# A change to a kernel

A Trainium2 kernel in raw Bass. Each change is traced through the code before it is run; then its result is given, and at the end why.

## The inputs

From the reference program:

~~~python
kernel_name = 'mk_perceiver_d1_seqx_r2_14e91f'
~~~

The reference program's inputs, by name, type and shape:

~~~text
x: float32 [1, 256, 512]
ctx_1024: float32 [1, 25088, 512]
L0_xattn_wi: float32 [512, 64]
L0_xattn_Wo: float32 [1024, 512]
L0_xattn_bo: float32 [512]
L0_attn_qK: float32 [512, 512]
L0_attn_qV: float32 [512, 512]
L0_attn_kK: float32 [512, 512]
L0_attn_kV: float32 [512, 512]
L0_attn_vK: float32 [512, 512]
L0_attn_vV: float32 [512, 512]
L0_attn_pK: float32 [512, 512]
L0_attn_pV: float32 [512, 512]
L0_attn_fK: float32 [2048, 512]
L0_attn_fV: float32 [2048, 512]
L0_ffn_w12: float32 [8, 2048, 512]
L0_ffn_w3: float32 [8, 512, 1024]
L0_ffn_gate_w: float32 [8, 512]
~~~

## The kernel

This version passes the check below. Parts that the changes do not touch are left out, as marked.

~~~python
from contextlib import ExitStack
import concourse.bass as bass
from concourse import mybir
F32 = mybir.dt.float32
F32R = mybir.dt.float32r
ALU = mybir.AluOpType
ACT = mybir.ActivationFunctionType
AX = mybir.AxisListType
P = 128
EPS = 1e-5
BIG = 3.0e38
def perceiver_layer(nc, x, ctxT, wi, Wo, bo, qKT, qV, kKT, kV, vKT, vV, pKT, pV, fKT, fV, w12T, w3T, gateT, out):
    T, C = x.shape
    S = ctxT.shape[1]
    DH = wi.shape[1]
# ... lines 16 to 19 left out
    ST = T // P
    KC = C // P
# ... lines 22 to 25 left out
    HEADS = 16
    D = C // HEADS
    HPC = P // D
# ... lines 29 to 34 left out
    SLOTS = 12
    CAP = P
    assert HALF0 == 256 and STEPS % 2 == 0 and ST == 2 and KC == 4 and 2 * DH == P
    PSCALE = float(C) ** -0.5
    HSCALE = float(D) ** -0.5
    XSCALE = float(DH) ** -0.5
    with ExitStack() as ctx:
        def sb(name, shape, dt=F32):
            return ctx.enter_context(nc.sbuf_tensor(name, shape, dt))
        def sem(name):
            return ctx.enter_context(nc.semaphore(name))
        bank = [ctx.enter_context(nc.psum_tensor(f"bank{i}", [P, 512], F32))[:] for i in range(4)]
        score_banks = ctx.enter_context(nc.psum_tensor("score_banks", [P, 4, 512], F32))
# ... lines 48 to 51 left out
        arena = sb("arena", [P, SLOTS + 2, UNIT])
        ctx_buf = arena[:, SLOTS - 2:SLOTS + 2, :].rearrange("p (b h) (k t) -> p b (h k) t", b=2, t=STEP)
        w_split = sb("w_split", [P, 4, 2, UNIT // 2], F32R)
        xg = sb("xg", [P, 2, KC, 2 * P], F32R)
        hidT = sb("hidT", [P, 2, HT, P], F32R)
        probs_at = here()
        probs = sb("probs", [P, ST, STEP])
        probsT_at = here()
        probsT = sb("probsT", [P, 4, 512])
        kv = sb("kv", [P, 2, HALF])
# ... lines 62 to 64 left out
        q_hi = hidT[:, 0, 0:2, :].rearrange("p a t -> p (a t)")
        q_lo = hidT[:, 1, 0:2, :].rearrange("p a t -> p (a t)")
        q_full = sb("q_full", [P, T])
        o_acc = sb("o_acc", [P, T])
        wi_sb = sb("wi_sb", [P, KC, DH])
        xres = sb("xres", [P, ST, C])
        hln = sb("hln", [P, ST, C])
        hT = sb("hT", [P, KC, T])
        ident = sb("ident", [P, P])
        ones = sb("ones", [P, P])
        fold = sb("fold", [P, P])
        causal = sb("causal", [P, 2, P])
        diag = sb("diag", [P, ST, P])
        gate_sb = sb("gate_sb", [P, KC, E])
        earlier = sb("earlier", [P, P])
        slot_id = sb("slot_id", [P, P])
        flag = sb("flag", [P, 1], mybir.dt.int32)
        h0 = kv[:]
        small = sb("small", [P, 512])
        small_used = [0]
        def over(name, at, shape):
            return nc.alloc_sbuf_tensor_at(name, shape, F32R, offset=at)
        def tiny(n):
# ... lines 88 to 106 left out
        h_max, h_bias, h_sum = (tiny(2 * 16).rearrange("p (r s c) -> p r s c", r=4, s=2) for _ in range(3))
        h_rsum = tiny(2 * 16).rearrange("p (r s c) -> p r s c", r=4, s=2)
# ... lines 109 to 121 left out
        both = tiny(ST)
# ... lines 123 to 125 left out
        val_sb = {m: arena[:, unit_slot[m + "V"], :].rearrange("p (k n) -> p k n", k=NT) for m in "kqvp"}
        FK_SLOTS, FV_SLOTS = (8, 9, 0, 1), (2, 3, 4, 5)
        wo_sb = arena[:, 8:10, :].rearrange("p a (g n) -> p (a g) n", n=C)
        wo_sum, wo_dup, bo_row = arena[:, 7, 0:C], arena[:, 7, C:2 * C], arena[0:1, 7, 2 * C:3 * C]
        ctx_flat = arena[:, SLOTS - 2:SLOTS + 2, :].rearrange("p a n -> p (a n)")
        E_sb = {m: ctx_flat[:, 1024 * i:1024 * (i + 1)].rearrange("p (s n) -> p s n", s=ST) for i, m in enumerate("kqvp")}
        ET_sb = {m: ctx_flat[:, 4096 + 1024 * (i % 3):4096 + 1024 * (i % 3 + 1)].rearrange("p (n t) -> p n t", t=T)
                 for i, m in enumerate("kqvp")}
# ... lines 134 to 143 stand in the diff
        sil = ctx_flat[:, 6144:7168].rearrange("p (b t) -> p b t", t=T)
        sel = over("sel", probs_at, [P, ST, E, CAP])[:]
        selT = over("selT", probsT_at, [P, 2, ST, P])[:]
        sel_now = over("sel_now", probsT_at + 2048, [P, ST, 2, CAP])[:]
        row_hi = over("row_hi", arena_at + 4 * SLOTS * UNIT, [P, ST, C])[:]
        row_lo = over("row_lo", arena_at + 4 * (SLOTS * UNIT + ST * C), [P, ST, C])[:]
        sil_g = arena[:, SLOTS + 1, 0:1024].rearrange("p (a n) -> p a n", a=2)
        hid_rows = arena[:, SLOTS + 1, 1024:2048].rearrange("p (a n) -> p a n", a=2)
        y_hi = over("y_hi", probsT_at + 4096, [P, C])[:]
        y_lo = over("y_lo", probsT_at + 6144, [P, C])[:]
        route_split = sb("route_split", [P, ST, E, 2], F32R)
# ... lines 155 to 162 left out
        memset_done, ident_done, ones_done, fold_done, causal_done, ids_done = (
            sem(n) for n in ("memset_done", "ident_done", "ones_done", "fold_done", "causal_done", "ids_done"))
# ... lines 165 to 171 left out
        def ev(name):
            if name not in events:
                events[name] = sem(name)
            return events[name]
        def nth(m, st):
            return ST * "kqvp".index(m) + st + 1
        TURNS = ["xT", "hT", "oT", "fT", "eT"]
# ... lines 179 to 194 left out
        def _(sp):
# ... lines 196 to 221 left out
            for i, (used, n) in enumerate((("key_scores", nth("v", 1)), ("k_out_ready", 1), ("q_out_ready", 1), ("v_out_ready", ST))):
# ... lines 223 to 228 left out
            for i, (used, n) in enumerate((("key_scores", nth("p", 1)), ("p_out_ready", ST), ("f_scores", 8), ("f_scores", 8))):
# ... lines 230 to 248 left out
        def _(pool):
            pool.memset(ident[:], 0.0).then_inc(memset_done, 1)
            pool.memset(fold[:], 0.0).then_inc(memset_done, 1)
            pool.memset(causal[:], 0.0).then_inc(memset_done, 1)
            pool.memset(ones[:], 1.0).then_inc(ones_done, 1)
            pool.memset(eps_col, EPS).then_inc(ones_done, 1)
            pool.wait_ge(memset_done, 3)
            pool.affine_select(out=ident[:], in_=ident[:], compare_op=ALU.not_equal, fill=1.0, base=0,
                               pattern=[[-1, P]], channel_multiplier=1).then_inc(ident_done, 1)
            for n, off in enumerate((0, DH, -DH)):
                if n:
                    pool.wait_ge(fold_done, n)
                pool.affine_select(out=fold[:], in_=fold[:], compare_op=ALU.not_equal, fill=1.0, base=off,
                                   pattern=[[-1, P]], channel_multiplier=1).then_inc(fold_done, 1)
            pool.affine_select(out=causal[:, 1, :], in_=causal[:, 1, :], compare_op=ALU.is_ge, fill=-1.0e30, base=0,
                               pattern=[[-1, P]], channel_multiplier=1).then_inc(causal_done, 1)
            pool.memset(earlier[:], 1.0).then_inc(memset_done, 1)
            pool.wait_ge(memset_done, 4)
            pool.affine_select(out=earlier[:], in_=earlier[:], compare_op=ALU.is_ge, fill=0.0, base=-1,
                               pattern=[[1, P]], channel_multiplier=-1).then_inc(ids_done, 1)
            pool.iota(slot_id[:], [[1, P]], base=0, channel_multiplier=0,
                      allow_small_or_imprecise_dtypes=True).then_inc(ids_done, 1)
            for e in range(E):
                pool.memset(expert_id[:, e:e + 1], float(e)).then_inc(ids_done, 1)
            for n, (unit, src) in enumerate((("kK", kKT), ("qK", qKT), ("vK", vKT), ("kV", kV), ("qV", qV), ("vV", vV), ("pK", pKT))):
                if n == 1:
                    pool.wait_ge(wo_in, 16)
                    pool.tensor_tensor(wo_sb[:, 0:4, :], wo_sb[:, 0:4, :], wo_sb[:, 4:8, :], ALU.add).then_inc(ev("wo_summed"), 1)
                    pool.wait_ge(ev("wo_summed"), 1)
                    pool.tensor_tensor(wo_sb[:, 0:2, :], wo_sb[:, 0:2, :], wo_sb[:, 2:4, :], ALU.add).then_inc(ev("wo_summed"), 1)
                    pool.wait_ge(ev("wo_summed"), 2)
                    pool.tensor_tensor(wo_sum, wo_sb[:, 0, :], wo_sb[:, 1, :], ALU.add).then_inc(ev("wo_summed"), 1)
# ... lines 281 to 289 left out
        def _(pe):
# ... lines 291 to 296 left out
            def scores(s, st, half):
# ... lines 298 to 300 left out
                for h in range(2):
                    o = score_banks[:, 2 * st + h, 0:half]
# ... lines 303 to 305 left out
            def turn(slot, blocks):
                for c, block_in in enumerate(blocks):
                    last = pe.transpose(turn_bank[slot][:, c * P:(c + 1) * P], block_in, ident[:])
                last.then_inc(turned, 1)
            def step(s, b, first=False, next_half=HALF):
# ... lines 311 to 334 left out
                def spread_fade():
                    pe.wait_ge(diag_ready, 2 * s)
                    pe.wait_ge(o_added, s)
                    pe.matmul(of_bank[:, T:2 * T], ones[:], diag[:].rearrange("p s q -> p (s q)"), start=True, stop=True)
                def pv(g):
# ... lines 340 to 351 left out
                    for h in range(2):
                        last = pe.matmul(of_bank[DH * h:DH * (h + 1), 0:T], v_rows[:, g, DH * h:DH * (h + 1)],
                                         probsT[:, g, h * T:(h + 1) * T], start=(g == 0), stop=(g == nt - 1))
# ... lines 355 to 367 left out
            def turn_rows(src, banks, name=None, tiles=range(ST)):
                for st in tiles:
                    if name:
                        pe.wait_ge(ev("ln_done"), normed(name, st))
                    for k in range(KC):
                        last = pe.transpose(banks[st][:, k * P:(k + 1) * P], src[:, st, k * P:(k + 1) * P], ident[:])
                    last.then_inc(ev("rows_turned"), 1)
            SB = [score_banks[:, i, :] for i in range(4)]
# ... lines 376 to 379 left out
            turn_rows(hln, SB, "x")
            pe.wait_ge(ev("hT_done"), 2 * (TURNS.index("xT") + 1))
            for k in range(KC):
                for h in range(2):
                    last = pe.matmul(turn_bank[0][DH * h:DH * (h + 1), 0:T], wi_sb[:, k, :], hT[:, k, :],
# ... lines 385 to 402 left out
                pe.matmul(SB[2 + st], ones[0:1, :], bo_row, start=True, stop=False)
                pe.matmul(SB[2 + st], q_full[0:DH, st * P:(st + 1) * P], wo_dup[0:DH, :], start=False,
                          stop=True).then_inc(ev("xattn_ready"), 1)
            pe.wait_ge(o_added, LAST + 1)
            for st in range(ST):
                pe.matmul(SB[st], o_acc[:, st * P:(st + 1) * P], wo_dup, start=True, stop=True).then_inc(ev("xattn_ready"), 1)
            def attn_arrived(unit):
# ... lines 410 to 416 stand in the diff
            def turn_key_probs(m, st, bk):
                for n in range(NT):
                    last = pe.transpose(bk[:, n * P:(n + 1) * P], E_sb[m][:, st, n * P:(n + 1) * P], ident[:])
                last.then_inc(ev("key_turned"), 1)
            T6, T7 = bank[2], bank[3]
            B = SB + [bank[0], bank[1]]
            turn_rows(hln, [T6, T7], "h", [0])
            def scores_of(m, st):
                if st == 0:
                    attn_arrived(m + "K")
                i = 2 * "kqv".index(m) + st
                key_scores(m, st, B[i])
            def turns_of(m, st, free=None):
# ... lines 430 to 435 left out
                turn_key_probs(m, st, (T6, T7)[st])
            def features_out(m, banks):
# ... lines 438 to 440 left out
                for c in range(KC):
                    for n in range(NT):
                        last = pe.matmul(banks[c // 2][:, (c % 2) * T:(c % 2 + 1) * T], val_sb[m][:, n, c * P:(c + 1) * P],
# ... lines 444 to 446 left out
            turn_rows(hln, [T6, T7], "h", [1])
# ... lines 448 to 456 left out
            features_out("k", B[0:2])
            turns_of("v", 0, nth("q", 0))
            turns_of("v", 1, nth("q", 1))
            features_out("q", B[2:4])
            attn_arrived("vV")
            for st in range(ST):
                pe.wait_ge(ev("key_probsT"), nth("v", st))
                for n in range(NT):
# ... lines 465 to 521 stand in the diff
            turns_of("p", 0)
            attn_arrived("pV")
            for st in range(ST):
                if st:
                    turns_of("p", st)
                pe.wait_ge(ev("key_probsT"), nth("p", st))
                for n in range(NT):
                    last = pe.matmul(B[2 + st], ET_sb["p"][:, n, st * P:(st + 1) * P], val_sb["p"][:, n, :],
                                     start=(n == 0), stop=(n == NT - 1))
                last.then_inc(ev("p_out_ready"), 1)
            turn_rows(hln, [T6, T7], "f", [0])
            FB = [SB, bank]
            def f_scores(st, n4):
                if n4 == 0:
                    pe.wait_ge(ev("hT_done"), ST * TURNS.index("fT") + st + 1)
                for k in range(KC):
                    last = pe.matmul(FB[st][n4], hT[:, k, st * P:(st + 1) * P],
                                     arena[:, FK_SLOTS[k], 512 * n4:512 * (n4 + 1)], start=(k == 0), stop=(k == KC - 1))
                last.then_inc(ev("f_scores"), 1)
            def f_turn(st):
                for n in range(NFT):
                    if n % 4 == 0:
                        pe.wait_ge(ev("f_exp"), 4 * st + n // 4 + 1)
                    last = pe.transpose(FB[st][n // 4][:, (n % 4) * P:(n % 4 + 1) * P], fE[:, st, n * P:(n + 1) * P], ident[:])
# ... lines 546 to 558 left out
            turn_rows(hln, [T6, T7], "f", [1])
# ... lines 560 to 569 left out
            turn_rows(hln, [T6, T7], "e")
            pe.wait_ge(ev("hT_done"), 2 * (TURNS.index("eT") + 1))
            pe.wait_ge(gate_in, 16)
            for st in range(ST):
                for k in range(KC):
                    last = pe.matmul(T6[:, st * E:(st + 1) * E], hT[:, k, st * P:(st + 1) * P], gate_sb[:, k, :],
# ... lines 576 to 579 left out
            counts = T6[:, ST * E:(2 * ST + 1) * E].rearrange("p (s e) -> p s e", e=E)
# ... lines 581 to 585 left out
            def dense_expert(e, b):
# ... lines 587 to 590 left out
                def hidden(j):
# ... lines 592 to 594 left out
                    for part in range(2):
                        col = 1024 * (j // 4) + 512 * part + (j % 4) * P
                        for k in range(KC):
                            last = pe.matmul(SB[j % 4][:, part * T:(part + 1) * T], w12[:, k, col:col + P], hT[:, k, :],
# ... lines 599 to 615 left out
            def gather(e):
                for k in range(KC):
                    for part, rows in enumerate((row_hi, row_lo)):
                        for st in range(ST):
                            last = pe.matmul(SB[2 * part + k // 2][:, (k % 2) * 2 * CAP:(k % 2 + 1) * 2 * CAP],
                                             rows[:, st, k * P:(k + 1) * P],
# ... lines 622 to 624 left out
            def turn_sel(e):
                pe.wait_ge(ev("sel_staged"), e + 2)
                for j in range(2):
                    for st in range(ST):
                        pe.transpose(SB[0][:, (ST * j + st) * P:(ST * j + st + 1) * P], sel_now[:, st, j, :].bitcast(F32), ident[:])
# ... lines 630 to 639 left out
            def sparse_expert(e, b, first=False, last_one=False):
# ... lines 641 to 645 left out
                x_hi, x_lo = (xg[:, part, :, b * CAP:(b + 1) * CAP] for part in range(2))
                for i in range(2 * KC):
# ... lines 648 to 650 left out
                    for n, (lhs, part) in enumerate(((x_hi, 0), (x_hi, 1), (x_lo, 0))):
                        for h in range(2):
                            last = pe.matmul(SB[2 * half + h], lhs[:, k, :], w[:, part, 512 * h:512 * (h + 1)],
                                             start=(k == 0 and n == 0), stop=(k == KC - 1 and n == 2))
                    last.then_inc(part_used, 1)
                def turn_hidden(half):
# ... lines 657 to 659 left out
                    for c in range(4):
                        last = pe.transpose(turn_b[:, c * P:(c + 1) * P], hid_rows[:, half, c * P:(c + 1) * P], ident[:])
# ... lines 662 to 675 left out
                for i in range(2 * KC, 12):
# ... lines 677 to 680 left out
                    for jj in range(2):
                        j = 2 * (i - 8) + jj
                        for n, (a, part) in enumerate(((0, 0), (0, 1), (1, 0))):
                            last = pe.matmul(y_b, hidT[:, a, j, :], w[:, part, jj, :], start=(j == 0 and n == 0),
# ... lines 685 to 707 left out
        def _(act):
            def k_high(s, half):
                for h in range(2):
                    rows = slice(DH * h, DH * (h + 1))
                    act.activation(k_split[rows, h, 0:half], kp_bank[rows, 0:half], ACT.Copy).then_inc(k_hi_done, 1)
            def k_copy(half):
                act.activation(k_full[:, 0:half], kp_bank[:, 0:half], ACT.Copy).then_inc(k_full_done, 1)
            def turn_out(slot, dst, n):
                act.activation(dst, turn_bank[slot][:, 0:n], ACT.Copy).then_inc(turn_out_act, 1)
            def step(s, b, first=False, next_half=HALF):
# ... lines 718 to 725 left out
                for st in range(ST):
                    act.wait_ge(max_ready, 2 * s + st + 1)
                    act.activation(probs[:, st, 0:2 * half].rearrange("p (h n) -> p h n", h=2),
                                   score_banks[:, 2 * st:2 * st + 2, 0:half], ACT.Exp, bias=neg_max[b][:, st:st + 1],
                                   accum_out=row_sum[:, st:st + 1]).then_inc(probs_ready, 1)
                if not first:
                    act.wait_ge(delta_ready, s)
                    act.activation(fade, neg_delta, ACT.Exp).then_inc(fade_ready, 1)
# ... lines 734 to 738 left out
                turn_out(slot, probsT[:, 1, :], 512)
                if nt == 4:
                    act.wait_ge(turned, u + 5)
                    turn_out(slot, probsT[:, 3, :], 512)
            def layer_norm_std(name, st):
                act.wait_ge(ev("ln_var"), normed(name, st))
                act.activation(std[:, st:st + 1], mv[:, st, 1:2], ACT.Sqrt, bias=eps_col).then_inc(ev("ln_std"), 1)
            def hT_out(name, banks, tiles=range(ST)):
                for st in tiles:
                    act.wait_ge(ev("rows_turned"), ST * TURNS.index(name) + st + 1)
                    act.activation(hT[:, :, st * P:(st + 1) * P], banks[st].rearrange("p (k t) -> p k t", k=KC),
                                   ACT.Copy).then_inc(ev("hT_done"), 1)
            SB = [score_banks[:, i, :] for i in range(4)]
            T6, T7 = bank[2], bank[3]
            B = SB + [bank[0][:], bank[1][:]]
# ... lines 754 to 759 left out
            hT_out("xT", SB)
            act.wait_ge(ev("q_ready"), 1)
            act.activation(q_hi, turn_bank[0][:, 0:T], ACT.Copy, scale=XSCALE).then_inc(ev("q_high"), 1)
            act.activation(q_full[:], turn_bank[0][:, 0:T], ACT.Copy).then_inc(ev("q_split"), 1)
# ... lines 764 to 769 left out
            for st in range(ST):
                layer_norm_std("x1", st)
                layer_norm_std("h", st)
                hT_out("hT", (T6, T7), [st])
            def high(e, b, i):
# ... lines 775 to 779 left out
                act.activation(w_split[:, i % 4, 0, :], raw, ACT.Copy).then_inc(part_high, 1)
            def soft_exp(m, st, src):
                act.wait_ge(ev("key_bias"), nth(m, st))
                act.activation(E_sb[m][:, st, :], src, ACT.Exp, bias=p_bias[m][:, st:st + 1], scale=PSCALE,
                               accum_out=p_sum[m][:, st:st + 1]).then_inc(ev("key_exp"), 1)
            def probsT_out(m, st):
                act.wait_ge(ev("key_turned"), nth(m, st))
                act.activation(ET_sb[m][:, :, st * P:(st + 1) * P], (T6, T7)[st][:].rearrange("p (n t) -> p n t", n=NT),
                               ACT.Copy).then_inc(ev("key_probsT"), 1)
            soft_exp("k", 0, B[0])
            soft_exp("k", 1, B[1])
            probsT_out("k", 0)
            soft_exp("q", 0, B[2])
            probsT_out("k", 1)
            soft_exp("q", 1, B[3])
            probsT_out("q", 0)
            soft_exp("v", 0, B[4])
            probsT_out("q", 1)
            soft_exp("v", 1, B[5])
            act.wait_ge(ev("k_out_ready"), 1)
            act.activation(kh[:, 0:2, :].rearrange("p c t -> p (c t)"), B[0], ACT.Copy).then_inc(ev("kh_done"), 1)
            probsT_out("v", 0)
# ... lines 802 to 826 stand in the diff
            probsT_out("p", 1)
            for st in range(ST):
                layer_norm_std("f", st)
            hT_out("fT", (T6, T7))
            fb = (SB, [b[:] for b in bank])
            for st in range(ST):
                act.wait_ge(ev("f_bias"), st + 1)
                for n4 in range(4):
                    act.activation(fE[:, st, n4 * 512:(n4 + 1) * 512], fb[st][n4], ACT.Exp, bias=p_bias["f"][:, st:st + 1],
                                   scale=PSCALE, accum_out=f_part[:, st, n4:n4 + 1]).then_inc(ev("f_exp"), 1)
# ... lines 837 to 839 left out
                for n4 in range(0, 4, 2):
# ... lines 841 to 843 left out
                    act.activation(fET[:, st, 4 * n4:4 * n4 + 4, :].rearrange("p n t -> p (n t)"), fb[st][n4], ACT.Copy).then_inc(ev("f_probsT"), 1)
            for st in range(ST):
                layer_norm_std("e", st)
            hT_out("eT", (T6, T7))
            for st in range(ST):
                act.wait_ge(ev("ln_done"), normed("e", st))
                act.wait_ge(ev("f_out_ready"), ST)
                act.activation(row_hi[:, st, :], hln[:, st, :], ACT.Copy).then_inc(ev("rows_high"), 1)
            act.wait_ge(ev("gap_ready"), 1)
            act.activation(second, gap, ACT.Exp).then_inc(ev("second_ready"), 1)
            def dense_expert(e):
                for j in range(HT):
# ... lines 856 to 859 left out
                    act.activation(sil[:, j % 4, :], SB[j % 4][:, 0:T], ACT.Silu).then_inc(silu_ready, 1)
            turn_b, y_b = bank[0], bank[1]
            def gathered_high(e):
                act.wait_ge(ev("gathered"), e + 2)
                act.activation(xg[:, 0].rearrange("p k t -> p (k t)"), score_banks[:, 0:2, :].rearrange("p a n -> p (a n)"),
                               ACT.Copy).then_inc(ev("xg_high"), 2)
            def sparse_expert(e, b, last_one=False):
# ... lines 867 to 869 left out
                def hidden_high(half):
                    act.wait_ge(ev("hid_turned"), 2 * e + half + 1)
                    act.activation(hidT[:, 0, 4 * half:4 * half + 4, :].rearrange("p j t -> p (j t)"), turn_b,
                                   ACT.Copy).then_inc(ev("hidT_high"), 1)
                if b == 0:
# ... lines 875 to 877 left out
                    act.activation(sel_now, sel[:, :, bass.ds(e, 2), :].bitcast(F32), ACT.Copy).then_inc(ev("sel_staged"), 2)
# ... lines 879 to 886 left out
                if b == 0:
                    act.wait_ge(ev("sel_turned"), e + 2)
                    act.activation(selT.rearrange("p e s t -> p (e s t)"), SB[0], ACT.Copy).then_inc(ev("selT_out"), 2)
# ... lines 890 to 896 left out
                act.activation(y_hi, y_b, ACT.Copy, scale=place_weight[:, b:b + 1]).then_inc(ev("y_high"), 1)
# ... lines 898 to 913 left out
        def _(dve):
            dve_steps = ev("dve_steps")
            count = [0]
            def then(ins):
                count[0] += 1
                ins.then_inc(dve_steps, 1)
                dve.wait_ge(dve_steps, count[0])
            def layer_norm(name, src, st, dst=hln):
                n = normed(name, st)
                then(dve.bn_stats(stats[st], src[:, st, :]))
                dve.bn_aggr(mv[:, st, :], stats[st]).then_inc(ev("ln_var"), 1)
                dve.wait_ge(ev("ln_std"), n)
                then(dve.reciprocal(rstd[:, st:st + 1], std[:, st:st + 1]))
                dve.tensor_scalar(dst[:, st, :], src[:, st, :], mv[:, st, 0:1], rstd[:, st:st + 1],
                                  ALU.subtract, ALU.mult).then_inc(ev("ln_done"), 1)
            def k_low(h, s, half):
                rows, other = slice(DH * h, DH * (h + 1)), slice(DH * (1 - h), DH * (2 - h))
                dve.wait_ge(k_hi_done, 2 * s + h + 1)
                dve.tensor_tensor(k_split[other, h, 0:half], k_full[rows, 0:half], k_split[rows, h, 0:half].bitcast(F32),
                                  ALU.subtract).then_inc(k_lo_done, 1)
            def turn_out(slot, dst):
                dve.tensor_copy(dst, turn_bank[slot][:]).then_inc(turn_out_dve, 1)
            def maxima(s, b, half, first=False):
                for st in range(ST):
                    dve.wait_ge(scores_ready, 2 * s + st + 1)
                    tile_max = (neg_max[b] if first else neg_chunk)[:, st:st + 1]
                    dve.tensor_reduce(tile_max, score_banks[:, 2 * st:2 * st + 2, 0:half], AX.XY, ALU.max,
# ... lines 941 to 945 left out
            def fade_diagonal(s):
                dve.wait_ge(fade_ready, s)
                for st in range(ST):
                    dve.tensor_scalar(diag[:, st, :], ident[:], fade[:, st:st + 1], None, ALU.mult).then_inc(diag_ready, 1)
            def step(s, b, first=False, next_half=HALF):
# ... lines 951 to 955 left out
                turn_out((slot + 1) % 2, probsT[:, 0, :])
                if next_half:
                    k_low(0, s + 1, next_half)
                if nt == 4:
                    dve.wait_ge(turned, u + 4)
                    turn_out((slot + 1) % 2, probsT[:, 2, :])
# ... lines 962 to 966 left out
                else:
                    dve.wait_ge(denom_done, s)
                    dve.tensor_tensor(denom, denom, fade, ALU.mult).then_inc(denom_scaled, 1)
                    dve.wait_ge(denom_scaled, s)
                    dve.tensor_tensor(denom, denom, row_sum, ALU.add).then_inc(denom_done, 1)
# ... lines 972 to 976 left out
                if first:
                    dve.tensor_copy(o_acc[:], of_bank[:, 0:T]).then_inc(o_added, 1)
                else:
                    dve.wait_ge(o_added, s)
                    dve.tensor_tensor(o_acc[:], o_acc[:], of_bank[:, T:2 * T], ALU.mult).then_inc(o_faded, 1)
                    dve.wait_ge(o_faded, s)
                    dve.tensor_tensor(o_acc[:], o_acc[:], of_bank[:, 0:T], ALU.add).then_inc(o_added, 1)
                if next_half:
                    fade_diagonal(s + 1)
            SB = [score_banks[:, i, :] for i in range(4)]
            T6, T7 = bank[2], bank[3]
            B = SB + [bank[0][:], bank[1][:]]
# ... lines 989 to 995 left out
            dve.scalar_tensor_tensor(out=q_lo, in0=turn_bank[0][:, 0:T], scalar=XSCALE, in1=q_hi.bitcast(F32),
                                     op0=ALU.mult, op1=ALU.subtract).then_inc(ev("q_split"), 1)
# ... lines 998 to 1007 left out
            then(dve.reciprocal(rdenom, denom))
            for st in range(ST):
                dve.wait_ge(ev("xattn_ready"), st + 1)
                then(dve.tensor_tensor(xres[:, st, :], xres[:, st, :], SB[2 + st], ALU.add))
            for st in range(ST):
                dve.wait_ge(ev("xattn_ready"), ST + st + 1)
                then(dve.scalar_tensor_tensor(out=xres[:, st, :], in0=SB[st], scalar=rdenom[:, st:st + 1], in1=xres[:, st, :],
                                              op0=ALU.mult, op1=ALU.add))
# ... lines 1016 to 1022 left out
            def soft_max(m, st, src):
                dve.wait_ge(ev("key_scores"), nth(m, st))
                then(dve.tensor_reduce(p_max[m][:, st:st + 1], src, AX.X, ALU.max))
                dve.tensor_scalar(p_bias[m][:, st:st + 1], p_max[m][:, st:st + 1], -PSCALE, None, ALU.mult).then_inc(ev("key_bias"), 1)
            def soft_norm(m, st):
                dve.wait_ge(ev("key_exp"), nth(m, st))
                then(dve.reciprocal(p_rsum[m][:, st:st + 1], p_sum[m][:, st:st + 1]))
                if m in "kq":
                    dve.tensor_scalar(E_sb[m][:, st, :], E_sb[m][:, st, :], p_rsum[m][:, st:st + 1], None, ALU.mult).then_inc(ev("key_normed"), 1)
            todo = [(m, st) for m in "kqv" for st in range(ST)]
            for i, (m, st) in enumerate(todo):
                soft_max(m, st, B[i])
                if i:
                    soft_norm(*todo[i - 1])
            soft_norm("v", 1)
            dve.wait_ge(ev("k_out_ready"), 1)
            dve.tensor_copy(kh[:, 2:4, :].rearrange("p c t -> p (c t)"), B[1]).then_inc(ev("kh_done"), 1)
            dve.wait_ge(ev("q_out_ready"), 1)
            dve.tensor_copy(qh[:, 2:4, :].rearrange("p c t -> p (c t)"), B[3]).then_inc(ev("qh_done"), 1)
# ... lines 1042 to 1084 stand in the diff
                soft_norm("p", st)
            for st in range(ST):
                dve.wait_ge(ev("p_out_ready"), st + 1)
                then(dve.scalar_tensor_tensor(out=h0[:, st, :], in0=B[2 + st], scalar=p_rsum["p"][:, st:st + 1],
                                              in1=h0[:, st, :], op0=ALU.mult, op1=ALU.add))
                layer_norm("f", h0, st)
            for st in range(ST):
                then(dve.tensor_tensor(xres[:, st, :], xres[:, st, :], h0[:, st, :], ALU.add))
            fb = (SB, [b[:] for b in bank])
            def f_maximum(st, n4):
                dve.wait_ge(ev("f_scores"), 4 * st + n4 + 1)
                then(dve.tensor_reduce(f_max[:, st, n4:n4 + 1], fb[st][n4], AX.X, ALU.max))
                if n4 == 3:
                    then(dve.tensor_reduce(p_max["f"][:, st:st + 1], f_max[:, st, :], AX.X, ALU.max))
                    dve.tensor_scalar(p_bias["f"][:, st:st + 1], p_max["f"][:, st:st + 1], -PSCALE, None, ALU.mult).then_inc(ev("f_bias"), 1)
            def feed_forward_sum(st):
                dve.wait_ge(ev("f_exp"), 4 * st + 4)
                then(dve.tensor_reduce(p_sum["f"][:, st:st + 1], f_part[:, st, :], AX.X, ALU.add))
                then(dve.reciprocal(p_rsum["f"][:, st:st + 1], p_sum["f"][:, st:st + 1]))
# ... lines 1104 to 1108 left out
            def feed_forward_out(st):
                dve.wait_ge(ev("f_out_ready"), st + 1)
                then(dve.scalar_tensor_tensor(out=xres[:, st, :], in0=fb[0][st], scalar=p_rsum["f"][:, st:st + 1],
                                              in1=xres[:, st, :], op0=ALU.mult, op1=ALU.add))
# ... lines 1113 to 1122 left out
            for i in range(4):
                then(low_part(0, 0, i))
# ... lines 1125 to 1129 left out
            dve.tensor_copy(logits, T6[:, 0:ST * E].rearrange("p (s e) -> p s e", s=ST)).then_inc(ev("logits_taken"), 1)
            dve.wait_ge(ev("logits_taken"), 1)
            ids = expert_id.unsqueeze(1).broadcast_to([P, ST, E])
            def wide(col):
                return col.unsqueeze(2).broadcast_to([P, ST, E])
            src = logits
            for n in range(2):
                then(dve.tensor_reduce(top[n], src, AX.X, ALU.max))
                then(dve.tensor_tensor(cand, src, wide(top[n]), ALU.is_lt))
                then(dve.scalar_tensor_tensor(out=cand, in0=cand, scalar=float(E), in1=ids, op0=ALU.mult, op1=ALU.add))
                then(dve.tensor_reduce(pick, cand, AX.X, ALU.min))
                then(dve.tensor_tensor(hot[n], ids, wide(pick), ALU.is_equal))
                if n == 0:
                    then(dve.scalar_tensor_tensor(out=rest, in0=hot[0], scalar=-BIG, in1=logits, op0=ALU.mult, op1=ALU.add))
                    src = rest
            dve.tensor_tensor(chosen, hot[0], hot[1], ALU.add).then_inc(ev("chosen_ready"), 1)
            dve.tensor_tensor(gap, top[1], top[0], ALU.subtract).then_inc(ev("gap_ready"), 1)
            dve.wait_ge(ev("second_ready"), 1)
            then(dve.tensor_scalar(both, second, 1.0, None, ALU.add))
            then(dve.reciprocal(first, both))
            then(dve.tensor_tensor(second, second, first, ALU.mult))
            then(dve.tensor_tensor(hot[0], hot[0], wide(first), ALU.mult))
            then(dve.tensor_tensor(hot[1], hot[1], wide(second), ALU.mult))
            then(dve.tensor_tensor(route, hot[0], hot[1], ALU.add))
            dve.wait_ge(ev("counted"), 1)
            counts = T6[:, ST * E:(2 * ST + 1) * E].rearrange("p (s e) -> p s e", e=E)
            then(dve.tensor_reduce(most, counts[:, 2, :], AX.X, ALU.max))
# ... lines 1157 to 1159 left out
            def gate_hidden(e):
                for j in range(HT):
                    g = HT * e + j
                    dve.wait_ge(silu_ready, g + 1)
                    dve.tensor_tensor(hid[:, j, :], sil[:, j % 4, :], SB[j % 4][:, T:2 * T], ALU.mult).then_inc(hid_ready, 1)
            def add_expert(e, b, col):
                dve.wait_ge(y_ready, e + 1)
                for st in range(ST):
                    if st or not isinstance(e, int) or e:
                        dve.wait_ge(ev("x_added"), 2 * e + st)
                    last = dve.scalar_tensor_tensor(out=xres[:, st, :], in0=bank[2 * b + st][:], scalar=col[:, st, :],
                                                    in1=xres[:, st, :], op0=ALU.mult, op1=ALU.add)
# ... lines 1172 to 1176 left out
            def gathered_low(e):
                dve.wait_ge(ev("gathered"), e + 2)
                dve.tensor_copy(xg[:, 1].rearrange("p k t -> p (k t)"),
                                score_banks[:, 2:4, :].rearrange("p a n -> p (a n)")).then_inc(ev("xg_low"), 2)
            def sparse_expert(e, b, last_one=False):
                def gate(half):
                    dve.wait_ge(silu_ready, 2 * e + half + 1)
                    dve.wait_ge(part_used, 12 * e + 7 + half)
                    dve.tensor_tensor(hid_rows[:, half, :], sil_g[:, half, :], SB[2 * half + 1], ALU.mult).then_inc(ev("hid_made"), 1)
                def hidden_low(half):
                    dve.wait_ge(ev("hidT_high"), 2 * e + half + 1)
                    hi, lo = (hidT[:, part, 4 * half:4 * half + 4, :].rearrange("p j t -> p (j t)") for part in range(2))
# ... lines 1189 to 1197 left out
                if b == 0:
                    dve.wait_ge(ev("sel_turned"), e + 2)
                    dve.tensor_reduce(place_weight, SB[1][:, 0:4].rearrange("p (j a) -> p j a", a=2), AX.X,
                                      ALU.add).then_inc(ev("weights_ready"), 2)
# ... lines 1202 to 1209 left out
                dve.scalar_tensor_tensor(out=y_lo, in0=bank[1][:], scalar=place_weight[:, b:b + 1], in1=y_hi.bitcast(F32),
                                         op0=ALU.mult, op1=ALU.subtract).then_inc(ev("y_low"), 1)
            with dve.If(crowded < 1):
                dve.scalar_tensor_tensor(out=place, in0=chosen, scalar=-1000.0, in1=counts[:, 0:2, :], op0=ALU.mult,
                                         op1=ALU.add).then_inc(ev("placed"), 1)
                dve.wait_ge(ev("placed"), 1)
                dve.tensor_scalar(place, place, 1000.0, None, ALU.add).then_inc(ev("placed"), 1)
# ... lines 1217 to 1239 left out
                for st in range(ST):
                    dve.tensor_tensor(xres[:, st, :], xres[:, st, :], bank[2 + st], ALU.add).then_inc(
# ... lines 1242 to 1251 left out
def kernel(x, ctx_1024, L0_xattn_wi, L0_xattn_Wo, L0_xattn_bo, L0_attn_qK, L0_attn_qV, L0_attn_kK, L0_attn_kV,
# ... lines 1253 to 1271 left out
    T, C = laid["x"].shape
# ... lines 1273 to 1276 left out
~~~

## The check

Each version is built for the chip and then run in the instruction-level simulator with its race detector on. The run must end, and the outputs must be finite and agree with the reference within bounds. A version can fail by a data race, a semaphore race, a deadlock, NaN or inf, wrong values, a read of memory that it has not written, or a refusal by the build. The simulator fills memory that was never written with NaN and refuses most reads of bytes that still belong to an earlier tile. The race detector takes semaphore waits and drains, with what follows from them, as order. Queue order serves between TensorE's matmuls and transposes, except in the row-tile case below; on another engine it does not order a compute instruction's write after an earlier compute instruction's read, whatever the distance. It also counts as data races, when nothing orders them, two engines on one PSUM bank and 32-partition quadrant, reads included; two matmuls from different row tiles of one tiling mode into one bank and quadrant; and two Pool instructions in which different Q7 cores both read or both write the same 16 partitions, the cores being counted from each operand's start partition. A wait on an engine's compute instruction covers its earlier compute instructions. Most reads of SBUF or PSUM bytes last written under another tensor's name are refused, padding included.

## Change 1, to the kernel above

~~~diff
--- before.py
+++ after.py
@@ -134,10 +134,9 @@
         qh = probs[:].rearrange("p s n -> p (s n)")[:, 0:1024].rearrange("p (c t) -> p c t", c=KC)
         kh = probs[:].rearrange("p s n -> p (s n)")[:, 1024:2048].rearrange("p (c t) -> p c t", c=KC)
         vh = probsT[:].rearrange("p g n -> p (g n)")[:, 0:1024].rearrange("p (s n) -> p s n", s=ST)
-        o_rows = probsT[:].rearrange("p g n -> p (g n)")[:, 1024:2048].rearrange("p (s n) -> p s n", s=ST)
-        hp0 = ctx_flat[:, 0:1024].rearrange("p (b c k) -> p b c k", b=2, c=KC)
-        hp1 = ctx_flat[:, 1024:3072].rearrange("p (b c k) -> p b c k", b=2, c=KC)
-        hpT = ctx_flat[:, 7168:8192].rearrange("p (b k) -> p b k", b=2)
+        hp0 = ctx_flat[:, 0:1024].rearrange("p (b r k) -> p b r k", b=2, r=HPC)
+        hp1 = ctx_flat[:, 1024:3072].rearrange("p (b r k) -> p b r k", b=2, r=HPC)
+        hpT = ctx_flat[:, 4096:7168].rearrange("p (b r k) -> p b r k", b=2, r=HPC)
         fE = ctx_flat[:, 0:4096].rearrange("p (s n) -> p s n", s=ST)
         fET = ctx_flat[:, 4096:8192].rearrange("p (s n t) -> p s n t", s=ST, t=P)
         hid = ctx_flat[:, 4096:6144].rearrange("p (j t) -> p j t", t=T)
@@ -410,7 +409,7 @@
                 slot = unit_slot[unit]
                 pe.wait_ge(unit_in[slot] if unit == "pV" else unit_first_in[slot], 16)
             def key_scores(m, st, bk):
-                pe.wait_ge(ev("hT_done"), ST * TURNS.index("oT" if m == "p" else "hT") + st + 1)
+                pe.wait_ge(ev("hT_done"), ST * TURNS.index("oT") + ST if m == "p" else ST * TURNS.index("hT") + st + 1)
                 for k in range(KC):
                     last = pe.matmul(bk, hT[:, k, st * P:(st + 1) * P], key_sb[m][:, k, :], start=(k == 0), stop=(k == KC - 1))
                 last.then_inc(ev("key_scores"), 1)
@@ -465,57 +464,51 @@
                     last = pe.matmul(B[4 + st], ET_sb["v"][:, n, st * P:(st + 1) * P], val_sb["v"][:, n, :],
                                      start=(n == 0), stop=(n == NT - 1))
                 last.then_inc(ev("v_out_ready"), 1)
-            def head_scores(r):
-                rows = slice(D * r, D * (r + 1))
-                if r == 0:
+            def head_scores(c):
+                if c == 0:
                     pe.wait_ge(ev("kh_done"), 2)
                     pe.wait_ge(ev("qh_done"), 2)
                 else:
-                    pe.wait_ge(ev("head_masked"), 3 * r)
-                for c in range(KC):
-                    last = pe.matmul(B[0][:, c * P:(c + 1) * P], qh[rows, c, 0:P], kh[rows, c, 0:P], start=True, stop=True)
+                    pe.wait_ge(ev("head_masked"), 3 * c)
+                for r in range(HPC):
+                    rows = slice(D * r, D * (r + 1))
+                    last = pe.matmul(B[0][:, r * P:(r + 1) * P], qh[rows, c, 0:P], kh[rows, c, 0:P], start=True, stop=True)
                 last.then_inc(ev("head_scores"), 1)
-                for c in range(KC):
-                    last = pe.matmul(B[1 + c // 2][:, (c % 2) * T:(c % 2 + 1) * T], qh[rows, c, P:T], kh[rows, c, :],
+                for r in range(HPC):
+                    rows = slice(D * r, D * (r + 1))
+                    last = pe.matmul(B[1 + r // 2][:, (r % 2) * T:(r % 2 + 1) * T], qh[rows, c, P:T], kh[rows, c, :],
                                      start=True, stop=True)
-                    if c % 2:
+                    if r % 2:
                         last.then_inc(ev("head_scores"), 1)
-            def head_turn(i):
-                r, c = i // KC, i % KC
+            def head_turns(c):
+                pe.wait_ge(ev("head_normed"), 2 * c + 2)
+                for r in range(HPC):
+                    i = HPC * c + r
+                    if i >= 3:
+                        pe.wait_ge(ev("head_turn_out"), i - 2)
+                    bk = (T6, T7, B[3])[i % 3]
+                    pe.transpose(bk[:, 0:P], hp0[:, c % 2, r, :], ident[:])
+                    pe.transpose(bk[:, P:2 * P], hp1[:, c % 2, r, 0:P], ident[:])
+                    pe.transpose(bk[:, 2 * P:3 * P], hp1[:, c % 2, r, P:2 * P], ident[:]).then_inc(ev("head_turned"), 1)
+            def head_out(c):
+                pe.wait_ge(ev("head_turn_out"), HPC * (c + 1))
                 if c == 0:
-                    pe.wait_ge(ev("head_probs"), 2 * KC * (r + 1))
-                if i >= 2:
-                    pe.wait_ge(ev("head_turn_out"), i - 1)
-                bk = (T6, T7)[i % 2]
-                pe.transpose(bk[:, 0:P], hp0[:, r % 2, c, :], ident[:])
-                pe.transpose(bk[:, P:2 * P], hp1[:, r % 2, c, 0:P], ident[:])
-                pe.transpose(bk[:, 2 * P:3 * P], hp1[:, r % 2, c, P:2 * P], ident[:]).then_inc(ev("head_turned"), 1)
-            def head_out(i):
-                r, c = i // KC, i % KC
-                pe.wait_ge(ev("head_turn_out"), i + 1)
-                if i == 0:
                     pe.wait_ge(ev("vh_done"), 2)
-                if c == 0 and r >= 2:
-                    pe.wait_ge(ev("o_rows_done"), r - 1)
-                ob = B[4 + r % 2][:, 0:2 * P].rearrange("p (s c d) -> p s c d", s=2, c=KC)
-                vcol = slice((HPC * c + r) * D, (HPC * c + r + 1) * D)
-                pe.matmul(ob[:, 0, c, :], hpT[:, i % 2, 0:P], vh[:, 0, vcol], start=True, stop=True)
-                pe.matmul(ob[:, 1, c, :], hpT[:, i % 2, P:2 * P], vh[:, 0, vcol], start=True, stop=False)
-                last = pe.matmul(ob[:, 1, c, :], hpT[:, i % 2, 2 * P:3 * P], vh[:, 1, vcol], start=False, stop=True)
-                if c == KC - 1:
-                    last.then_inc(ev("head_out_ready"), 1)
+                for a, keys, queries, start, stop in ((0, 0, 0, True, True), (1, 0, 1, True, False), (2, 1, 1, False, True)):
+                    for r in range(HPC):
+                        col = (c % 2) * T + queries * P
+                        last = pe.matmul(B[4 + c // 2][D * r:D * (r + 1), col:col + P],
+                                         vh[:, keys, (HPC * c + r) * D:(HPC * c + r + 1) * D],
+                                         hpT[:, c % 2, r, a * P:(a + 1) * P], start=start, stop=stop)
+                if c % 2:
+                    last.then_inc(ev("rows_turned"), 1)
             head_scores(0)
-            for r in range(HPC):
-                if r + 1 < HPC:
-                    head_scores(r + 1)
-                for c in range(KC):
-                    i = KC * r + c
-                    head_turn(i)
-                    if i:
-                        head_out(i - 1)
-            head_out(HPC * KC - 1)
-            pe.wait_ge(ev("o_rows_done"), HPC)
-            turn_rows(o_rows, [T6, T7])
+            head_scores(1)
+            for c in range(KC):
+                head_turns(c)
+                if c + 2 < KC:
+                    head_scores(c + 2)
+                head_out(c)
             attn_arrived("pK")
             for st in range(ST):
                 key_scores("p", st, B[st])
@@ -802,25 +795,26 @@
             probsT_out("v", 1)
             act.wait_ge(ev("q_out_ready"), 1)
             act.activation(qh[:, 0:2, :].rearrange("p c t -> p (c t)"), B[2], ACT.Copy).then_inc(ev("qh_done"), 1)
-            def head_turn_out(i):
-                act.wait_ge(ev("head_turned"), i + 1)
-                if i >= 2 and i % 2 == 0:
-                    pass
-                act.activation(hpT[:, i % 2, 0:3 * P], (T6, T7)[i % 2][:, 0:3 * P], ACT.Copy).then_inc(ev("head_turn_out"), 1)
-            def head_exp(r):
-                act.wait_ge(ev("head_bias"), 2 * r + 2)
-                for c in range(KC):
-                    act.activation(hp0[:, r % 2, c, :], hp0[:, r % 2, c, :], ACT.Exp, bias=h_bias[:, r, 0, c:c + 1], scale=HSCALE,
-                                   accum_out=h_sum[:, r, 0, c:c + 1]).then_inc(ev("head_probs"), 1)
-                    act.activation(hp1[:, r % 2, c, :], hp1[:, r % 2, c, :], ACT.Exp, bias=h_bias[:, r, 1, c:c + 1], scale=HSCALE,
-                                   accum_out=h_sum[:, r, 1, c:c + 1]).then_inc(ev("head_probs"), 1)
+            def head_turn_out(c):
+                for r in range(HPC):
+                    i = HPC * c + r
+                    act.wait_ge(ev("head_turned"), i + 1)
+                    act.activation(hpT[:, c % 2, r, :], (T6, T7, B[3])[i % 3][:, 0:3 * P], ACT.Copy).then_inc(ev("head_turn_out"), 1)
+            def head_exp(c):
+                act.wait_ge(ev("head_bias"), 2 * c + 2)
+                for r in range(HPC):
+                    for half, hp in enumerate((hp0, hp1)):
+                        act.activation(hp[:, c % 2, r, :], hp[:, c % 2, r, :], ACT.Exp, bias=h_bias[:, c, half, r:r + 1],
+                                       scale=HSCALE, accum_out=h_sum[:, c, half, r:r + 1]).then_inc(ev("head_probs"), 1)
             head_exp(0)
-            for r in range(HPC):
-                for c in range(KC):
-                    head_turn_out(KC * r + c)
-                if r + 1 < HPC:
-                    head_exp(r + 1)
-            hT_out("oT", (T6, T7))
+            head_exp(1)
+            for c in range(KC):
+                head_turn_out(c)
+                if c + 2 < KC:
+                    head_exp(c + 2)
+                if c % 2:
+                    act.wait_ge(ev("rows_turned"), ST * TURNS.index("oT") + c // 2 + 1)
+                    act.activation(hT[:, c - 1:c + 1, :].rearrange("p k t -> p (k t)"), B[4 + c // 2], ACT.Copy).then_inc(ev("hT_done"), 1)
             soft_exp("p", 0, B[0])
             probsT_out("p", 0)
             soft_exp("p", 1, B[1])
@@ -1042,43 +1036,38 @@
             for st in range(ST):
                 dve.wait_ge(ev("v_out_ready"), st + 1)
                 dve.tensor_scalar(vh[:, st, :], B[4 + st], p_rsum["v"][:, st:st + 1], None, ALU.mult).then_inc(ev("vh_done"), 1)
-            def head_softmax(r):
-                if r == 0:
+            def head_softmax(c):
+                if c == 0:
                     dve.wait_ge(causal_done, 1)
-                if r >= 2:
-                    dve.wait_ge(ev("head_turned"), KC * (r - 1))
-                dve.wait_ge(ev("head_scores"), 3 * r + 1)
-                dve.tensor_tensor(hp0[:, r % 2], B[0].rearrange("p (c k) -> p c k", c=KC),
-                                  causal[:, 1:2, :].broadcast_to([P, KC, P]), ALU.add).then_inc(ev("head_masked"), 1)
+                if c >= 2:
+                    dve.wait_ge(ev("head_turned"), HPC * (c - 1))
+                dve.wait_ge(ev("head_scores"), 3 * c + 1)
+                dve.tensor_tensor(hp0[:, c % 2], B[0].rearrange("p (r k) -> p r k", r=HPC),
+                                  causal[:, 1:2, :].broadcast_to([P, HPC, P]), ALU.add).then_inc(ev("head_masked"), 1)
                 for half in range(2):
-                    dve.wait_ge(ev("head_scores"), 3 * r + 2 + half)
-                    dve.tensor_tensor(hp1[:, r % 2, 2 * half:2 * half + 2, :], B[1 + half].rearrange("p (c k) -> p c k", c=2),
+                    dve.wait_ge(ev("head_scores"), 3 * c + 2 + half)
+                    dve.tensor_tensor(hp1[:, c % 2, 2 * half:2 * half + 2, :], B[1 + half].rearrange("p (r k) -> p r k", r=2),
                                       causal[:].rearrange("p b k -> p (b k)").unsqueeze(1).broadcast_to([P, 2, T]),
                                       ALU.add).then_inc(ev("head_masked"), 1)
-                dve.wait_ge(ev("head_masked"), 3 * r + 3)
-                dve.tensor_reduce(h_max[:, r, 0, :], hp0[:, r % 2], AX.X, ALU.max).then_inc(ev("head_max"), 1)
-                dve.tensor_reduce(h_max[:, r, 1, :], hp1[:, r % 2], AX.X, ALU.max).then_inc(ev("head_max"), 1)
+                dve.wait_ge(ev("head_masked"), 3 * c + 3)
+                dve.tensor_reduce(h_max[:, c, 0, :], hp0[:, c % 2], AX.X, ALU.max).then_inc(ev("head_max"), 1)
+                dve.tensor_reduce(h_max[:, c, 1, :], hp1[:, c % 2], AX.X, ALU.max).then_inc(ev("head_max"), 1)
                 for half in range(2):
-                    dve.wait_ge(ev("head_max"), 2 * r + 1 + half)
-                    dve.tensor_scalar(h_bias[:, r, half, :], h_max[:, r, half, :], -HSCALE, None, ALU.mult).then_inc(ev("head_bias"), 1)
-            def head_rows(r):
-                dve.wait_ge(ev("head_probs"), 2 * KC * (r + 1))
-                then(dve.reciprocal(h_rsum[:, r], h_sum[:, r]))
-                dve.wait_ge(ev("head_out_ready"), r + 1)
-                ob = B[4 + r % 2][:, 0:2 * P].rearrange("p (s c d) -> p s c d", s=2, c=KC)
-                dst = o_rows.rearrange("p s (c r d) -> p s c r d", c=KC, r=HPC)[:, :, :, r, :]
-                for st in range(ST):
-                    ins = dve.tensor_tensor(dst[:, st], ob[:, st], h_rsum[:, r, st, :].unsqueeze(2).broadcast_to([P, KC, D]), ALU.mult)
-                    if st == ST - 1:
-                        ins.then_inc(ev("o_rows_done"), 1)
-                    else:
-                        then(ins)
+                    dve.wait_ge(ev("head_max"), 2 * c + 1 + half)
+                    dve.tensor_scalar(h_bias[:, c, half, :], h_max[:, c, half, :], -HSCALE, None, ALU.mult).then_inc(ev("head_bias"), 1)
+            def head_norm(c):
+                dve.wait_ge(ev("head_probs"), 2 * HPC * (c + 1))
+                then(dve.reciprocal(h_rsum[:, c], h_sum[:, c]))
+                for half, hp in enumerate((hp0, hp1)):
+                    dve.tensor_tensor(hp[:, c % 2], hp[:, c % 2],
+                                      h_rsum[:, c, half, :].unsqueeze(2).broadcast_to([P, HPC, (half + 1) * P]),
+                                      ALU.mult).then_inc(ev("head_normed"), 1)
             head_softmax(0)
             head_softmax(1)
-            for r in range(HPC):
-                head_rows(r)
-                if r + 2 < HPC:
-                    head_softmax(r + 2)
+            for c in range(KC):
+                head_norm(c)
+                if c + 2 < KC:
+                    head_softmax(c + 2)
             for st in range(ST):
                 soft_max("p", st, B[st])
             for st in range(ST):
~~~

### Trace

1. The hunks, in order.
- Hunk 1 drops `o_rows`, renames the axes of `hp0` and `hp1` to (b, r, k), and moves `hpT` from `ctx_flat[:, 7168:8192]` to `ctx_flat[:, 4096:7168]`, shape [P, 2, HPC, k].
- Hunk 2 makes `key_scores("p", st)` wait on `hT_done` at `ST * TURNS.index("oT") + ST` for both tiles.
- Hunk 3 (TensorE) swaps the loops in `head_scores`: the call fixes chunk `c` and the inner loop runs over `r`. Transposes rotate over T6, T7, `B[3]`. `head_out` writes transposed output into `B[4 + c // 2]` and increments `rows_turned`. The waits on `o_rows_done` and the call `turn_rows(o_rows, ...)` go.
- Hunk 4 (ScalarE) regroups `head_exp` and `head_turn_out` by `c`, and copies `B[4 + c // 2]` into `hT` in place of `hT_out("oT", ...)`.
- Hunk 5 (VectorE) reindexes `head_softmax`, and replaces `head_rows` by `head_norm`, which scales `hp0` and `hp1` in place and increments `head_normed`.

2. Constants. `KC == 4` gives C = 512, so D = 512 / 16 = 32 and HPC = 128 / 32 = 4. `ST == 2` gives T = 256. `hpT` holds 3072 elements, and 3072 / (2 × 4) = 384 = 3P, which matches the source `[:, 0:3 * P]` of the copy. `hp0` is [P, 2, 4, 128] and `hp1` is [P, 2, 4, 256]; since HPC equals KC, neither shape moves.

3. The first loop of `head_scores(0)`. The line is `pe.matmul(B[0][:, r * P:(r + 1) * P], qh[rows, c, 0:P], kh[rows, c, 0:P], start=True, stop=True)` with `rows = slice(D * r, D * (r + 1))`.
- r = 0: operands on partitions 0–31, output `B[0]` columns 0–127.
- r = 1: operands on partitions 32–63, columns 128–255.
- r = 2: partitions 64–95, columns 256–383.
- r = 3: partitions 96–127, columns 384–511.

Each stationary operand is [32, 128], so each output spans all 128 partitions, which is all four quadrants of `B[0]`. The Trainium skill, "TensorE: Matmul & The Clock Gate", states that the row position of a tile is the start partition of the operands, and that K = 32 matmuls in distinct row groups run concurrently. These four matmuls are therefore row tiles 0, 32, 64 and 96 of one tiling mode, aimed at one bank.

4. Does anything order them? Between the four matmuls stands no `wait_ge` and no drain. The only increment is `last.then_inc(ev("head_scores"), 1)` after the loop, and the waits on `kh_done` and `qh_done` come before it. The check accepts queue order between TensorE instructions except across row tiles. It names two matmuls from different row tiles of one tiling mode into one bank and quadrant, when nothing orders them, as a data race, so disjoint columns do not help. The Trainium skill, "PSUM — Partial Sum Buffer", agrees: different row tiles cannot use one bank at the same time, and software must synchronise them. The pair r = 0, r = 1 is a data race on `B[0]` on every schedule.

5. How the old code avoided it. There `rows` was fixed for the call, so all twelve matmuls shared one row tile. The next row tile waited on `head_masked` at `3 * r`, which followed VectorE's waits on `head_scores` up to `3 * r`. The new code keeps that wait between calls, but the row tile now changes inside a call.

6. The second loop repeats the fault. `B[1 + r // 2][:, (r % 2) * T:(r % 2 + 1) * T]` puts r = 0 and 1 into `B[1]`, and r = 2 and 3 into `B[2]`. Each bank receives two row tiles back to back, with an increment but no wait between them.

7. Could the build refuse first? The operand slices at partitions 0, 32, 64, 96 were all used by the old calls. In `head_out` the stationary `vh[:, keys, ...]` is [128, 32], the moving `hpT[:, c % 2, r, a * P:(a + 1) * P]` is [128, 128], and the output is `[D * r:D * (r + 1), col:col + P]`, 32 partitions starting at 32r. The Trainium skill, "TensorE: Matmul & The Clock Gate", gives exactly this form for column tiles. The copies on ScalarE read PSUM and write SBUF, 512 columns on each side for `hT[:, c - 1:c + 1, :]`. The printed operands are legal, and no tensor is added; one semaphore, `head_normed`, replaces `o_rows_done` and `head_out_ready`.

8. Is `head_scores(0)` reached? Its waits are `kh_done` 2 and `qh_done` 2, unchanged, and each is incremented once by ScalarE and once by VectorE in untouched lines. Nothing that the diff edits executes earlier, apart from the "hT" branch of `key_scores`, whose value is as before.

9. Counts after that point.
- `head_masked` rises by 3 per `head_softmax`; `head_scores(1)` needs 3, `head_scores(3)` needs 9.
- `head_probs` rises by 8 per `head_exp`; `head_norm(0)` needs 8, `head_norm(3)` needs 32.
- `head_normed` rises by 2; `head_turns(c)` needs 2, 4, 6, 8.
- `head_turned` reaches 16. `head_softmax(2)` needs 4, given by `head_turns(0)`, which protects slot 0 of `hp0` and `hp1`.
- Bank rotation: i = 3 reuses T6 after `head_turn_out` 1 (copy of i = 0); i = 15 uses T6 after 13 (copy of i = 12).

TensorE runs scores 0, scores 1, turns 0, scores 2, out 0. ScalarE runs exp 0, exp 1, then `head_turn_out(0)`. `head_exp(1)` needs `head_bias` 4 from `head_softmax(1)`, which needs only scores 1, so no cycle forms.

10. Reuse of `hpT`. Slot 0 is rewritten at i = 8 after `head_turned` 9; that transpose follows `head_out(0)` on TensorE, and a wait on an engine's compute instruction covers its earlier compute instructions. The new range overlaps `ET_sb` for k, q, v; the first copy waits on `head_turned` 1, which follows the v matmuls in the same way.

11. Accumulation in `head_out`. Each r owns one quadrant. Per quadrant the order is a = 0 (start, columns `col`), a = 1 (start, next 128 columns), a = 2 (accumulate onto a = 1). No other start falls in that quadrant between a = 1 and a = 2. For odd `c` the starts clear bits over finished columns only, and the data stays.

12. Output hand-over. `rows_turned` stands at 4 after xT and hT, and rises at c = 1 and c = 3. ScalarE waits for 5 and 6, and raises `hT_done` to 5 and 6. `key_scores("p")` waits for 2 × 2 + 2 = 6, needed because each copy holds two chunks for all tokens. `B[4]` and `B[5]` are written after `vh_done` 2. The body of `turns_of`, which decides the later reuse of T6 and T7, is left out.

13. Weighing. The counts close, the new operands are legal, and the values of `head_out` look right. The fault of step 4 holds on every schedule and is met at the second matmul of `head_scores(0)`, before any other changed code; step 6 repeats it. The forecast is a data race: different row tiles writing one PSUM bank and quadrant with no wait between them.

Verdict before the run: it fails with a data race (chance of passing: 3 in 100).

### Result

The version failed with a data race.

~~~text
PsumBankConflict: PSUM bank conflict (core 0): PE WRITE(score_banks) and the earlier PE WRITE(score_banks) both use PSUM bank 4, partitions 0-31, and nothing orders them: the earlier instruction is PE instruction #1230 and engine PE is only synchronized with PE instructions through #1221. PSUM collision: two Tensor Engine matmuls from different row tiles (stationary operands at SBUF partitions 0 and 32, tiling mode 32x128) write the same PSUM bank quadrant (partitions 0-127 and 0-127) without ordering. The PE array runs different row tiles of one tiling mode concurrently; on trn2 this is NRT error 1004 (PSUM_COLLISION) at 4 or more fp32 columns per matmul and silently wrong sums at 1-2 columns.
Prior Instruction I-813 :  PE Matmult wait:S[qh_done]>=2 out=[dt.float32@score_banks_set:[[2048, 128], [1, 128]]] in=[dt.float32@probs_set+1024:[[2048, 32], [1, 128]], dt.float32@probs_set:[[2048, 32], [1, 128]]] start_tensor_calc=True stop_tensor_calc=True tile_size=(32, 128) tile_position=(0, 0) 
Current Instruction I-814 :  PE Matmult out=[dt.float32@score_banks_set+128:[[2048, 128], [1, 128]]] in=[dt.float32@probs_set+66560:[[2048, 32], [1, 128]], dt.float32@probs_set+65536:[[2048, 32], [1, 128]]] start_tensor_calc=True stop_tensor_calc=True tile_size=(32, 128) tile_position=(32, 0) 
~~~

## Trying a fix

Steps 3 and 4 found this: I-813 and I-814 are r = 0 and r = 1 of `head_scores(0)`, SBUF partitions 0 and 32, mode 32x128, both writing PSUM bank 4, which is `B[0]`. Step 6's `B[1]` and `B[2]` need the same cure: one bank per row tile, leaving T6 and T7 for transposes.

~~~diff
--- before.py
+++ after.py
@@ -473,9 +473,9 @@
                 for r in range(HPC):
                     rows = slice(D * r, D * (r + 1))
-                    last = pe.matmul(B[0][:, r * P:(r + 1) * P], qh[rows, c, 0:P], kh[rows, c, 0:P], start=True, stop=True)
+                    last = pe.matmul(B[r][:, 0:P], qh[rows, c, 0:P], kh[rows, c, 0:P], start=True, stop=True)
                 last.then_inc(ev("head_scores"), 1)
                 for r in range(HPC):
                     rows = slice(D * r, D * (r + 1))
-                    last = pe.matmul(B[1 + r // 2][:, (r % 2) * T:(r % 2 + 1) * T], qh[rows, c, P:T], kh[rows, c, :],
+                    last = pe.matmul(B[r][:, P:3 * P], qh[rows, c, P:T], kh[rows, c, :],
                                      start=True, stop=True)
                     if r % 2:
@@ -485,7 +485,7 @@
                 for r in range(HPC):
                     i = HPC * c + r
-                    if i >= 3:
-                        pe.wait_ge(ev("head_turn_out"), i - 2)
-                    bk = (T6, T7, B[3])[i % 3]
+                    if i >= 2:
+                        pe.wait_ge(ev("head_turn_out"), i - 1)
+                    bk = (T6, T7)[i % 2]
                     pe.transpose(bk[:, 0:P], hp0[:, c % 2, r, :], ident[:])
                     pe.transpose(bk[:, P:2 * P], hp1[:, c % 2, r, 0:P], ident[:])
@@ -800,5 +800,5 @@
                     i = HPC * c + r
                     act.wait_ge(ev("head_turned"), i + 1)
-                    act.activation(hpT[:, c % 2, r, :], (T6, T7, B[3])[i % 3][:, 0:3 * P], ACT.Copy).then_inc(ev("head_turn_out"), 1)
+                    act.activation(hpT[:, c % 2, r, :], (T6, T7)[i % 2][:, 0:3 * P], ACT.Copy).then_inc(ev("head_turn_out"), 1)
             def head_exp(c):
                 act.wait_ge(ev("head_bias"), 2 * c + 2)
@@ -1042,10 +1042,9 @@
                 if c >= 2:
                     dve.wait_ge(ev("head_turned"), HPC * (c - 1))
-                dve.wait_ge(ev("head_scores"), 3 * c + 1)
-                dve.tensor_tensor(hp0[:, c % 2], B[0].rearrange("p (r k) -> p r k", r=HPC),
+                dve.wait_ge(ev("head_scores"), 3 * c + 3)
+                dve.tensor_tensor(hp0[:, c % 2], score_banks[:, 0:4, 0:P],
                                   causal[:, 1:2, :].broadcast_to([P, HPC, P]), ALU.add).then_inc(ev("head_masked"), 1)
                 for half in range(2):
-                    dve.wait_ge(ev("head_scores"), 3 * c + 2 + half)
-                    dve.tensor_tensor(hp1[:, c % 2, 2 * half:2 * half + 2, :], B[1 + half].rearrange("p (r k) -> p r k", r=2),
+                    dve.tensor_tensor(hp1[:, c % 2, 2 * half:2 * half + 2, :], score_banks[:, 2 * half:2 * half + 2, P:3 * P],
                                       causal[:].rearrange("p b k -> p (b k)").unsqueeze(1).broadcast_to([P, 2, T]),
                                       ALU.add).then_inc(ev("head_masked"), 1)
~~~

Each row tile r now writes only `B[r]`, 384 of its 512 columns. VectorE waits for `3 * c + 3` before reading, since all four banks take writes until then. `kh_done` and `qh_done` free the banks at first, `head_masked` later. Transposes alternate over T6 and T7 with a wait for `i - 1`, which closes for all 16. The remaining risks are a four-bank read and faults in the column-tiled `head_out` that the first message hid. A pass is likely. Chance of passing: 85 in 100.

The patched version passed the check.

The run confirms that one bank per row tile, with two turn banks, passes; the patched version was not run on a chip. The patch cures the fault and gives up `B[3]` as third turn bank and the overlap of the first mask with the second loop. "All four banks take writes until then" is false: `B[0]` and `B[1]` are finished at `3 * c + 2`. The wait for `i - 1` guards 14 turns, from i = 2, not "all 16".

## Why change 1 failed

The deciding rule is in the check's own terms: matmuls from different row tiles of one mode into one bank and quadrant need an order. Before the change, `rows` was fixed for a call and the wait on `head_masked` at `3 * r` stood between row tiles. A chip would be harmed: the message names error 1004 at four or more fp32 columns, and these matmuls write 128 or 256.

The trace in hindsight. The forecast was right, and steps 3 and 4 decided it. Step 6's second fault had no run of its own; the patched version removes both together. Step 5 is false in one number: the old call held eight matmuls, four in each loop, not twelve. Step 6 misplaces the increment: it sits on the second matmul of each pair, so not even an increment stands between the two row tiles. Neither slip touches the fault. Step 12 left `turns_of` open, since its body is left out; the patched version leaves that body unchanged and passes. Step 9's rotation over three banks was never run to its end, since the patched version uses two.

To carry over. When a loop swap makes the operand start partition of matmuls with K below 128 change inside the inner loop, list the output bank and quadrants of each row tile. Two row tiles of one tiling mode on one bank and quadrant need a wait or an explicit drain between them, or separate banks or quadrants, even with disjoint columns.
